# A change to a kernel

A Trainium2 kernel in raw Bass. Each change is traced through the code before it is run; then its result is given, and at the end why.

## The inputs

From the reference program:

~~~python
kernel_name = 'mk_adj_resnorm_d2_adj_r2_fd17ea'
_drawn_inputs = setup_inputs
def setup_inputs(seed: int=0):
    np.random.seed(seed)
    _w = jnp.asarray
    def _rec_inputs():
        import jax
        import jax.numpy as jnp
        _gk = jax.random.key(seed)
        x = -0.000125 + 0.9999 * jax.random.normal(jax.random.fold_in(_gk, 1), (8, 1024, 256), jnp.float32)
        _a = jax.random.bernoulli(jax.random.fold_in(_gk, 2), 0.00390625, (1024, 1024))
        _af = _a.astype(jnp.float32)
        adj = _af
        return (x, adj)
    x, adj = _rec_inputs()
    def _L0_gnn_setup():
        import jax, jax.numpy as jnp
        import numpy as np
        ALPHA = 0.2
        key = jax.random.key(seed)
        k0, k1, k2, k3 = jax.random.split(key, 4)
        B, N, C, F = (64, 512, 256, 256)
        x = jax.random.normal(k0, (B, N, C), dtype=jnp.float32)
        W = jax.random.normal(k1, (C, F), dtype=jnp.float32) * (1.414 / np.sqrt(C + F))
        a = jax.random.normal(k2, (2 * F, 1), dtype=jnp.float32) * (1.414 / np.sqrt(2 * F + 1))
        beta = jnp.ones((1,), dtype=jnp.float32)
        mask = (jax.random.uniform(k3, (N, N)) < 0.3).astype(jnp.float32)
        return {'x': x, 'W': W, 'a': a, 'beta': beta, 'mask': mask}
    _L0_gnn_all = _L0_gnn_setup()
    _L0_gnn_in = {k: v for k, v in _L0_gnn_all.items() if k in ('W', 'a', 'beta')}
    del _L0_gnn_all
    def _L1_gnn_setup():
        import jax, jax.numpy as jnp
        import numpy as np
        B, N, F_IN, F_OUT = (16, 1024, 256, 256)
        key = jax.random.key(seed)
        k1, k2, k3 = jax.random.split(key, 3)
        x = jax.random.normal(k1, (B, N, F_IN), dtype=jnp.float32)
        adj = jax.random.uniform(k2, (N, N), dtype=jnp.float32)
        bound = np.sqrt(6.0 / F_OUT)
        weight = jax.random.uniform(k3, (F_IN, F_OUT), dtype=jnp.float32, minval=-bound, maxval=bound)
        bias = jnp.zeros((F_OUT,), dtype=jnp.float32)
        return {'x': x, 'adj': adj, 'weight': weight, 'bias': bias}
    _L1_gnn_all = _L1_gnn_setup()
    _L1_gnn_in = {k: v for k, v in _L1_gnn_all.items() if k in ('weight', 'bias')}
    del _L1_gnn_all
    return {'x': x, 'adj': adj, 'L0_gnn_W': _L0_gnn_in['W'], 'L0_gnn_a': _L0_gnn_in['a'], 'L0_gnn_beta': _L0_gnn_in['beta'], 'L1_gnn_weight': _L1_gnn_in['weight'], 'L1_gnn_bias': _L1_gnn_in['bias']}
def setup_inputs(seed=0):
    import zlib
    import numpy as np
    out = dict(_drawn_inputs(seed))
    spreads = {'L1_gnn_bias': (0.0, 0.1)}
    factors = {'L0_gnn_a': 6.23}
    for name, (base, spread) in spreads.items():
        noise = np.random.default_rng([zlib.crc32(name.encode()), seed]).standard_normal(out[name].shape)
        drawn = base * np.exp(spread * noise) if base else spread * noise
        out[name] = jnp.asarray(drawn.astype(out[name].dtype))
    for name, factor in factors.items():
        out[name] = (out[name] * factor).astype(out[name].dtype)
    return out
~~~

## The kernel

This version passes the check below. Parts that the changes do not touch are left out, as marked.

~~~python
from contextlib import ExitStack
import concourse.bass as bass
import concourse.mybir as mybir
F32 = mybir.dt.float32
F32R = mybir.dt.float32r
ALU = mybir.AluOpType
ACT = mybir.ActivationFunctionType
AXX = mybir.AxisListType.X
P = 128
B, N, D = 8, 1024, 256
T = N // P
C = D // P
NT = B * T
PAIRS = T // 2
HALF = T // 2 * P
# ... lines 16 to 23 stand in the diff
        def sb(name, shape, dt=F32):
            return ctx.enter_context(nc.sbuf_tensor(name, shape, dt))
        def pb(name):
# ... lines 27 to 32 stand in the diff
        w0_hi = sb("w0_hi", [P, C, D], F32R)
        w0_lo = sb("w0_lo", [P, C, D], F32R)
        w1_hi = sb("w1_hi", [P, C, D], F32R)
        w1_lo = sb("w1_lo", [P, C, D], F32R)
        ident = sb("ident", [P, P])
        beta_ident = sb("beta_ident", [P, P])
        bias_bc = sb("bias_bc", [P, D])
        beta_bc = sb("beta_bc", [P, 1])
# ... lines 41 to 47 stand in the diff
        rest_any = sb("rest_any", [P, T])
# ... lines 49 to 92 stand in the diff
        bank_mix = pb("bank_mix")
        bank_acc = [pb(f"bank_acc{i}") for i in range(4)]
        x_in = [sem(f"x_in{s}") for s in range(XS // 2)]
        out_done = [sem(f"out_done{s}") for s in range(XS // 2)]
        xT_in = [sem(f"xT_in{q}") for q in range(2)]
        adj_in = [sem(f"adj_in{t}") for t in range(T)]
        adjT_in = [sem(f"adjT_in{k}") for k in range(2)]
# ... lines 100 to 102 left out
        v_done, w0_rounded, w1_rounded, w_split = sem("v_done"), sem("w0_rounded"), sem("w1_rounded"), sem("w_split")
# ... lines 104 to 107 left out
        deg_done, deg_clamped, deg_rooted, dis_ready = (
            sem("deg_done"), sem("deg_clamped"), sem("deg_rooted"), sem("dis_ready"))
        x_rounded, x_split = sem("x_rounded"), sem("x_split")
        h_done, h_rounded, h_split = sem("h_done"), sem("h_rounded"), sem("h_split")
        s_ready, s2row_done, s2b_ready = sem("s_ready"), sem("s2row_done"), sem("s2b_ready")
        z_ready, leaky_done, max_done, negmax_done = (
            sem("z_ready"), sem("leaky_done"), sem("max_done"), sem("negmax_done"))
        exp_done, prob_ready = sem("exp_done"), sem("prob_ready")
        pt_done, pt_rounded, pt_split = sem("pt_done"), sem("pt_rounded"), sem("pt_split")
        att_done, eu_done, em_done, elu_done = sem("att_done"), sem("eu_done"), sem("em_done"), sem("elu_done")
        r_done, stats_done, mv_done, ve_done = sem("r_done"), sem("stats_done"), sem("mv_done"), sem("ve_done")
# ... lines 119 to 126 stand in the diff
        def wait(eng, signal, count):
            if not isinstance(count, int) or count > 0:
                eng.wait_ge(signal, count)
        def live(b, t, shift=0):
            return not isinstance(b, int) or 0 <= T * b + t + shift < NT
        def batch_live(b):
            return not isinstance(b, int) or 0 <= b < B
        def steps(eng, step):
# ... lines 135 to 138 left out
                    for t in range(T):
                        step(b, half, u, t)
# ... lines 141 to 146 stand in the diff
            return (T * u + t + shift) % XS
        def adjT_step(b, t):
            k = T * b + t + 1 if isinstance(b, int) else -1
            return k if 0 <= k < T else None
        def deg_steps(b, t):
            g = T * b + t if isinstance(b, int) else T
# ... lines 153 to 155 left out
        def _(sp):
            def load_xT(b, q):
                m = b * PAIRS + q
                wait(sp, h_done, m - 1)
                sp.dma_start(xT_sb[:, q % 2, :, :], xT[m]).then_inc(xT_in[q % 2], 16)
            def load_x(b, u, q):
                s = slot(u, 2 * q)
                sp.dma_start(x1[:, s:s + 2, :], x[b * PAIRS + q]).then_inc(x_in[s // 2], 16)
            def round_(b, half_before, u):
                for c, q in ((b + 1, 2), (b + 1, 3), (b + 2, 0), (b + 2, 1)):
                    if batch_live(c):
                        load_xT(c, q)
# ... lines 168 to 174 stand in the diff
                    if batch_live(b - 1) and batch_live(b + 1):
                        sp.wait_ge(out_done[s // 2], (half_before + 1) * 16)
                        load_x(b + 1, 1 - u, q)
            load_xT(0, 0)
            sp.dma_start(w0_raw, W0).then_inc(w0_in, 16)
            sp.dma_start(a_bc, a.to_broadcast([P, 2 * D])).then_inc(a_in, 16)
            load_xT(0, 1)
            sp.dma_start(beta_bc[:, :], beta.to_broadcast([P, 1])).then_inc(beta_in, 16)
# ... lines 183 to 207 left out
            with sp.Fori(0, (B - 4) // 2) as i:
# ... lines 209 to 211 left out
                round_(b, (b - 1) // 2, b % 2)
            for s in range(XS // 2):
# ... lines 214 to 246 stand in the diff
                    one = slice(k, k + 1)
                    pool.wait_ge(ve_done, n)
                    pool.tensor_tensor(rstd[:, one], var_eps[:, one], neg_half[:, 0:1], ALU.pow).then_inc(rstd_done, 1)
                    pool.wait_ge(rstd_done, n)
                    pool.tensor_tensor(mean_rstd[:, one], mv[:, k, 0:1], rstd[:, one],
                                       ALU.mult).then_inc(mean_rstd_done, 1)
                    pool.wait_ge(mean_rstd_done, n)
                    pool.tensor_tensor(shift[:, one], mean_rstd[:, one], neg_one[:, 0:1],
# ... lines 255 to 278 stand in the diff
            act.wait_ge(w0_in, 16)
# ... lines 280 to 289 stand in the diff
                    s = slot(u, 2 * q + i)
# ... lines 291 to 296 stand in the diff
                act.wait_ge(s2row_done, b * 2 + i + 1)
                nc.scalar.activation(s2b[:, i * HALF:(i + 1) * HALF], bank_mix[:, :], ACT.Copy).then_inc(s2b_ready, 1)
            for q in range(PAIRS):
                act.wait_ge(h_done, q + 1)
                nc.scalar.activation(h_hi[:, 0, 2 * q:2 * q + 2, :], bank_acc[q][:, :].rearrange(
                    "p (j d) -> p j d", j=2), ACT.Copy).then_inc(h_rounded, 1)
            act.wait_ge(w1_in, 16)
# ... lines 304 to 318 stand in the diff
                    round_h(b + 1, 1 - u, t)
                if batch_live(b + 1) and t == 5:
# ... lines 321 to 337 stand in the diff
                        nc.scalar.activation(pt_hi[:, 4 * i:4 * i + 4, :], bank_pt[i][:, :].rearrange(
                            "p (k q) -> p k q", k=4), ACT.Copy).then_inc(pt_rounded, 1)
                if live(b, t, -1):
                    k, s = (t - 1) % SR, slot(u, t, -1)
                    act.wait_ge(shift_done, n)
                    nc.scalar.activation(x1[:, s, :], x1[:, s, :], ACT.Identity, scale=rstd[:, k:k + 1],
                                         bias=shift[:, k:k + 1]).then_inc(x1_ready, 1)
                if batch_live(b - 1) and t >= 4:
                    normalize_out(b - 1, 1 - u, t - 4)
                if live(b, t, 3):
                    tz = (t + 3) % T
# ... lines 349 to 361 stand in the diff
                    nc.scalar.activation(adjT_raw[k % 2], adjT_lo[:, k, :].bitcast(F32), ACT.Abs,
                                         accum_out=rest_sum[:, k:k + 1]).then_inc(adjT_checked, 1)
            steps(act, step)
        @block.vector
        def _(dve):
            dve.memset(row_max[:, :], 0.0)
            dve.wait_ge(w0_in, 16)
            dve.wait_ge(a_in, 16)
            for c in range(C):
                for j in range(2):
                    last = dve.tensor_tensor_reduce(out=products[:, 2 * c + j, :], in0=w0_raw[:, c, :], in1=a_bc[:, j * D:(j + 1) * D],
                                                    scale=1.0, scalar=0.0, op0=ALU.mult, op1=ALU.add,
                                                    accum_out=v12[:, c, j:j + 1])
            last.then_inc(v_done, 1)
            dve.wait_ge(w0_rounded, 1)
            dve.tensor_tensor(w0_lo[:, :, :], w0_raw, w0_hi[:, :, :].bitcast(F32), ALU.subtract).then_inc(w_split, 1)
# ... lines 378 to 412 stand in the diff
                    k = (t + 2) % ZR
                    dve.wait_ge(z_ready, n + 3)
                    dve.scalar_tensor_tensor(out=score[:, k, :], in0=score[:, k, :], scalar=SLOPE,
                                             in1=score[:, k, :], op0=ALU.mult, op1=ALU.max).then_inc(leaky_done, 1)
                if live(b, t, -1):
                    k = (t - 1) % SR
                    dve.bn_aggr(mv[:, k, :], stats[:, k, :]).then_inc(mv_done, 1)
                    if live(b, t, 2):
                        dve.wait_ge(leaky_done, n + 3)
                    dve.wait_ge(mv_done, n)
                    dve.tensor_scalar(var_eps[:, k:k + 1], mv[:, k, 1:2], EPS, None, ALU.add).then_inc(ve_done, 1)
                if live(b, t, 1):
                    k, m = (t + 1) % SR, (t + 1) % T
                    dve.wait_ge(exp_done, n + 2)
# ... lines 427 to 434 stand in the diff
                    m = (t + 2) % T
                    if isinstance(b, int) and n + 2 < T:
                        dve.wait_ge(adj_in[m], 16)
                    if not live(b, t, -1):
                        dve.wait_ge(leaky_done, n + 3)
                    dve.tensor_tensor_reduce(out=score[:, k % ZR, :], in0=score[:, k % ZR, :], in1=adj_sb[:, m, :],
                                             scale=1.0, scalar=-3.4e38, op0=ALU.mult, op1=ALU.max,
# ... lines 442 to 448 stand in the diff
                                    bank_att[:, D:D + 4].rearrange("p (j v) -> p j v", v=2)).then_inc(s_ready, 1)
                if live(b, t, 2):
                    k = (t + 2) % SR
                    dve.wait_ge(max_done, n + 3)
# ... lines 453 to 462 stand in the diff
                        dve.tensor_tensor(pt_lo[:, 4 * i:4 * i + 4, :], bank_pt[i][:, :].rearrange(
                            "p (k q) -> p k q", k=4), pt_hi[:, 4 * i:4 * i + 4, :].bitcast(F32),
                            ALU.subtract).then_inc(pt_split, 1)
# ... lines 466 to 473 stand in the diff
                    dve.bn_stats(stats[:, k, :], x1[:, slot(u, t), :]).then_inc(stats_done, 1)
                if out_pair:
                    for i in range(2):
                        dve.bn_aggr(o_mv[:, i, :], o_stats[:, i, :]).then_inc(omv_done, 1)
# ... lines 478 to 484 stand in the diff
                    dve.tensor_copy(adjT_hi[:, k, :], adjT_raw[k % 2]).then_inc(adjT_rounded, 1)
                    dve.wait_ge(adjT_rounded, k + 1)
                    dve.tensor_tensor(adjT_lo[:, k, :], adjT_raw[k % 2], adjT_hi[:, k, :].bitcast(F32),
                                      ALU.subtract).then_inc(adjT_split, 1)
                for m in deg_steps(b, t):
                    dve.wait_ge(adj_in[m], 16)
                    dve.reduce_sum(deg[:, m:m + 1], adj_sb[:, m, :], AXX).then_inc(deg_done, 1)
                i = deg_group(b, t)
                if i is not None:
                    cols = slice(4 * i, 4 * i + 4)
# ... lines 495 to 498 left out
                if i is not None:
                    cols = slice(4 * i, 4 * i + 4)
                    dve.wait_ge(deg_rooted, i + 1)
                    dve.tensor_tensor(dis[:, cols], dis[:, cols], deg_pos[:, cols], ALU.mult).then_inc(dis_ready, 1)
                if isinstance(b, int) and T * b + t == T - 1:
# ... lines 504 to 506 left out
                    dve.reduce_max(rest_max[:, :], bank_mix[0:1, 0:T], AXX).then_inc(rest_max_done, 1)
                    dve.wait_ge(rest_max_done, 1)
                    dve.tensor_scalar(need_rest[:, :], rest_max[:, :], 0.0, None, ALU.is_gt).then_inc(need_rest_ready, 1)
# ... lines 510 to 519 stand in the diff
            dve.wait_ge(beta_in, 16)
            dve.tensor_scalar(beta_ident[:, :], ident[:, :], beta_bc[:, :], None, ALU.mult).then_inc(beta_done, 1)
            steps(dve, step)
        @block.tensor
        def _(pe):
            def product(bank, lhs, rhs, pieces, first=True, last=True, skip=False):
                passes = [(l, r, p) for p in pieces for l, r in ((0, 0), (0, 1), (1, 0))]
                for j, (l, r, p) in enumerate(passes):
# ... lines 528 to 542 stand in the diff
                    at = s_at + 2 * j
                    for c in range(C):
                        pe.matmul(bank_s[:, at:at + 2], xT_sb[:, q % 2, c, cols], v12[:, c, :],
# ... lines 546 to 552 stand in the diff
            def s2_rows(b, par, i):
                if i == 0:
                    pe.wait_ge(s_ready, b * PAIRS + PAIRS)
                for j in range(4):
                    mm = pe.transpose(bank_mix[:, j * P:(j + 1) * P],
                                      s12[:, par, 4 * i + j, 1:2].to_broadcast([P, P]), ident[:, :])
                mm.then_inc(s2row_done, 1)
            def attend(u, i):
                return product(bank_att[:, 0:D], [lambda k, p=p: p[:, k, :] for p in (pt_hi, pt_lo)],
                               [lambda k, h=h: h[:, u, k, 0:D] for h in (h_hi, h_lo)],
# ... lines 563 to 657 stand in the diff
                    loaded.append(pe.value_load(need_rest[0:1, 0:1], min_val=0, max_val=1))
# ... lines 659 to 685 left out
~~~

## The check

Each version is built for the chip and then run in the instruction-level simulator with its race detector on. The run must end, and the outputs must be finite and agree with the reference within bounds. A version can fail by a data race, a semaphore race, a deadlock, NaN or inf, wrong values, a read of memory that it has not written, or a refusal by the build. The simulator fills memory that was never written with NaN and refuses most reads of bytes that still belong to an earlier tile.

## Change 1, to the kernel above

~~~diff
--- before.py
+++ after.py
@@ -16,8 +16,8 @@
 SLOPE = 0.2
 EPS = 1e-5
 TINY = 1.2e-38
-ZR = 4
-SR = 4
+ZR = 2
+SR = 2
 XS = 2 * T
 def build(nc, x, xT, adj, adjT, W0, a, beta, W1, bias, out):
     with ExitStack() as ctx:
@@ -27,6 +27,8 @@
             return ctx.enter_context(nc.psum_tensor(name, [P, 512], F32))
         def sem(name):
             return ctx.enter_context(nc.semaphore(name))
+        def rings(columns):
+            return [columns[:, i, :] for i in range(columns.shape[1])]
         adj_sb = sb("adj_sb", [P, T, N])
         adjT_hi = sb("adjT_hi", [P, T, N], F32R)
         adjT_lo = sb("adjT_lo", [P, T, N], F32R)
@@ -41,7 +43,7 @@
         deg = sb("deg", [P, T])
         deg_pos = sb("deg_pos", [P, T])
         dis = sb("dis", [P, T])
-        neg_half = sb("neg_half", [P, T])
+        neg_half = sb("neg_half", [P, T // 2])
         neg_one = sb("neg_one", [P, 2])
         ones = sb("ones", [P, 1])
         rest_sum = sb("rest_sum", [P, T])
@@ -49,44 +51,34 @@
         rest_max = sb("rest_max", [1, 1])
         need_rest = sb("need_rest", [1, 1], mybir.dt.int32)
         xT_sb = sb("xT_sb", [P, 2, C, 2 * P])
-        xs_hi = sb("xs_hi", [P, 2, C, 2 * P], F32R)
-        xs_lo = sb("xs_lo", [P, 2, C, 2 * P], F32R)
+        xs_hi = sb("xs_hi", [P, C, 2 * P], F32R)
+        xs_lo = sb("xs_lo", [P, C, 2 * P], F32R)
         h_hi = sb("h_hi", [P, 2, T, D], F32R)
         h_lo = sb("h_lo", [P, 2, T, D], F32R)
         s12 = sb("s12", [P, 2, T, 2])
         s2b = sb("s2b", [P, N])
         score = sb("score", [P, ZR, N])
-        row_max = sb("row_max", [P, SR])
-        neg_max = sb("neg_max", [P, SR])
-        row_sum = sb("row_sum", [P, SR])
-        inv_sum = sb("inv_sum", [P, SR])
+        prob = sb("prob", [P, N])
         pt_hi = sb("pt_hi", [P, T, P], F32R)
         pt_lo = sb("pt_lo", [P, T, P], F32R)
-        whole = sb("whole", [P, D])
-        whole_h = sb("whole_h", [P, 2, D])
-        elu = sb("elu", [P, 2, D])
+        elu = sb("elu", [P, D])
+        (row_max, neg_max, row_sum, inv_sum, var_eps, rstd, mean_rstd, shift) = rings(
+            sb("per_row", [P, 8, SR]))
+        o_var_eps, o_rstd, o_mean_rstd, o_shift = rings(sb("o_per_row", [P, 4, 2]))
         stats = sb("stats", [P, SR, 6])
         mv = sb("mv", [P, SR, 2])
-        var_eps = sb("var_eps", [P, SR])
-        rstd = sb("rstd", [P, SR])
-        mean_rstd = sb("mean_rstd", [P, SR])
-        shift = sb("shift", [P, SR])
         x1 = sb("x1", [P, XS, D])
-        x1t_hi = sb("x1t_hi", [P, C * P], F32R)
-        x1t_lo = sb("x1t_lo", [P, C * P], F32R)
-        sup_hi = sb("sup_hi", [P, 2, D], F32R)
-        sup_lo = sb("sup_lo", [P, 2, D], F32R)
+        x1s_hi = sb("x1s_hi", [P, 2, D], F32R)
+        x1s_lo = sb("x1s_lo", [P, 2, D], F32R)
+        gt_hi = sb("gt_hi", [P, 2, C, HALF], F32R)
+        gt_lo = sb("gt_lo", [P, 2, C, HALF], F32R)
         o_stats = sb("o_stats", [P, 2, 6])
         o_mv = sb("o_mv", [P, 2, 2])
-        o_var_eps = sb("o_var_eps", [P, 2])
-        o_rstd = sb("o_rstd", [P, 2])
-        o_mean_rstd = sb("o_mean_rstd", [P, 2])
-        o_shift = sb("o_shift", [P, 2])
         v12 = sb("v12", [P, C, 2])
-        w0_raw = score[:, 3, 0:C * D].rearrange("p (c d) -> p c d", c=C)
-        a_bc = score[:, 3, C * D:C * D + 2 * D]
-        w1_raw = score[:, 2, 0:C * D].rearrange("p (c d) -> p c d", c=C)
-        products = score[:, 1, :].rearrange("p (v d) -> p v d", v=2 * C)
+        w0_raw = s2b[:, 0:C * D].rearrange("p (c d) -> p c d", c=C)
+        a_bc = s2b[:, C * D:C * D + 2 * D]
+        w1_raw = score[:, 1, 0:C * D].rearrange("p (c d) -> p c d", c=C)
+        products = prob[:, :].rearrange("p (v d) -> p v d", v=2 * C)
         adjT_raw = [x1[:, T + 4 * k:T + 4 * k + 4, :].rearrange("p s d -> p (s d)") for k in range(2)]
         bank_pt = [pb("bank_pt0"), pb("bank_pt1")]
         bank_att = pb("bank_att")
@@ -119,8 +111,9 @@
         rstd_done, x1_ready, x1b_done = sem("rstd_done"), sem("x1_ready"), sem("x1b_done")
         mean_rstd_done, shift_done = sem("mean_rstd_done"), sem("shift_done")
         omean_rstd_done, oshift_done = sem("omean_rstd_done"), sem("oshift_done")
-        x1t_done, x1t_rounded, x1t_split = sem("x1t_done"), sem("x1t_rounded"), sem("x1t_split")
-        sup_done, sup_rounded, sup_split = sem("sup_done"), sem("sup_rounded"), sem("sup_split")
+        x1s_done = sem("x1s_done")
+        x1s_rounded, x1s_split, x1s_used = sem("x1s_rounded"), sem("x1s_split"), sem("x1s_used")
+        gt_rounded, gt_split, product_done = sem("gt_rounded"), sem("gt_split"), sem("product_done")
         acc_done, r2_done, ostats_done, omv_done, ove_done, orstd_done, result_ready = (
             sem("acc_done"), sem("r2_done"), sem("ostats_done"), sem("omv_done"), sem("ove_done"),
             sem("orstd_done"), sem("result_ready"))
@@ -141,6 +134,8 @@
             for b in (B - 1, B):
                 for t in range(T):
                     step(b, b // 2, b % 2, t)
+        def x0_part(buffer, q):
+            return buffer[:, q // 2, :, q % 2 * 2 * P:(q % 2 + 1) * 2 * P]
         def deg_group(b, t):
             return {-1: 0, 2: 1}.get(T * b + t) if isinstance(b, int) else None
         def slot(u, t, shift=0):
@@ -168,7 +163,7 @@
                 for q in range(PAIRS):
                     s = slot(1 - u, 2 * q)
                     if batch_live(b - 1):
-                        sp.wait_ge(result_ready, (b - 1) * PAIRS + q + 1)
+                        sp.wait_ge(result_ready, (b - 1) * PAIRS + q + 2)
                         sp.dma_start(out[(b - 1) * PAIRS + q], x1[:, s:s + 2, :]).then_inc(out_done[s // 2], 16)
                 for q in range(PAIRS):
                     s = slot(1 - u, 2 * q)
@@ -214,33 +209,45 @@
                 sp.wait_ge(out_done[s], 16 * (B // 2))
         @block.gpsimd
         def _(pool):
-            pool.memset(neg_half[:, :], -0.5)
-            pool.memset(neg_one[:, :], -1.0)
+            pool.memset(neg_half[:, :], -0.5).then_inc(omean_rstd_done, 1)
+            pool.memset(neg_one[:, :], -1.0).then_inc(result_ready, 1)
             pool.memset(ones[:, :], 1.0)
             pool.memset(ident[:, :], 0.0).then_inc(const_done, 1)
             pool.wait_ge(const_done, 1)
             pool.affine_select(out=ident[:, :], in_=ident[:, :], compare_op=ALU.not_equal, fill=1.0, base=0,
                                pattern=[[-1, P]], channel_multiplier=1).then_inc(const_done, 1)
             pool.wait_ge(const_done, 2)
-            def rest_of_h(b, par, q):
-                pool.wait_ge(h_rounded, b * PAIRS + q + 1)
-                pool.tensor_tensor(h_lo[:, par, 2 * q:2 * q + 2, :], whole_h[:, :, :],
-                                   h_hi[:, par, 2 * q:2 * q + 2, :].bitcast(F32), ALU.subtract).then_inc(h_split, 1)
+            def rest_of_x(b, q):
+                pool.wait_ge(x_rounded, b * PAIRS + q + 1)
+                pool.tensor_tensor(xs_lo[:, :, :], xT_sb[:, q % 2, :, :], xs_hi[:, :, :].bitcast(F32),
+                                   ALU.subtract).then_inc(x_split, 1)
             def step(b, half, u, t):
                 n = b * T + t
+                if batch_live(b + 1) and t == 0:
+                    rest_of_x(b + 1, 0)
                 if live(b, t, -2):
-                    pool.wait_ge(x1t_rounded, n - 1)
-                    pool.tensor_tensor(x1t_lo[:, :], whole[:, :], x1t_hi[:, :].bitcast(F32),
-                                       ALU.subtract).then_inc(x1t_split, 1)
+                    k, s = (t - 2) % T, slot(u, t, -2)
+                    wait(pool, x1s_used, n - 3)
+                    if isinstance(b, int) and n in (2, 6):
+                        pool.wait_ge(dis_ready, n // 4 + 1)
+                    pool.wait_ge(x1_ready, n - 1)
+                    if live(b, t, -1):
+                        pool.wait_ge(r_done, n)
+                    pool.tensor_tensor(elu[:, :], x1[:, s, :], dis[:, k:k + 1].to_broadcast([P, D]),
+                                       ALU.mult).then_inc(x1s_done, 1)
+                    pool.wait_ge(x1s_rounded, n - 1)
+                    pool.wait_ge(x1s_done, n - 1)
+                    pool.tensor_tensor(x1s_lo[:, t % 2, :], elu[:, :], x1s_hi[:, t % 2, :].bitcast(F32),
+                                       ALU.subtract).then_inc(x1s_split, 1)
                 if batch_live(b - 1) and t >= 4:
                     m = (b - 1) * PAIRS + t - 3
-                    wait(pool, result_ready, m - 1)
+                    pool.wait_ge(result_ready, m)
                     pool.wait_ge(ove_done, m)
                     pool.tensor_tensor(o_rstd[:, :], o_var_eps[:, :], neg_half[:, 0:2], ALU.pow).then_inc(orstd_done, 1)
                     pool.wait_ge(orstd_done, m)
                     pool.tensor_tensor(o_mean_rstd[:, :], o_mv[:, :, 0], o_rstd[:, :],
                                        ALU.mult).then_inc(omean_rstd_done, 1)
-                    pool.wait_ge(omean_rstd_done, m)
+                    pool.wait_ge(omean_rstd_done, m + 1)
                     pool.tensor_tensor(o_shift[:, :], o_mean_rstd[:, :], neg_one[:, :], ALU.mult).then_inc(oshift_done, 1)
                 if live(b, t, -1):
                     k = (t - 1) % SR
@@ -255,24 +262,22 @@
                                        ALU.mult).then_inc(shift_done, 1)
                 if live(b, t, -2):
                     s = slot(u, t, -2)
-                    pool.wait_ge(sup_rounded, n - 1)
-                    pool.tensor_tensor(sup_lo[:, t % 2, :], whole[:, :], sup_hi[:, t % 2, :].bitcast(F32),
-                                       ALU.subtract).then_inc(sup_split, 1)
                     if isinstance(b, int) and n == 2:
                         pool.wait_ge(bias_in, 16)
+                    pool.wait_ge(x1s_split, n - 1)
                     pool.tensor_tensor(x1[:, s, :], x1[:, s, :], bias_bc[:, :], ALU.add).then_inc(x1b_done, 1)
                 if live(b, t):
                     s = slot(u, t)
                     pool.wait_ge(x_in[s // 2], (half + 1) * 16)
                     pool.wait_ge(elu_done, n + 1)
-                    pool.tensor_tensor(x1[:, s, :], x1[:, s, :], elu[:, t % 2, :], ALU.add).then_inc(r_done, 1)
-                if batch_live(b + 1) and t < 4:
-                    rest_of_h(b + 1, 1 - u, t)
+                    pool.tensor_tensor(x1[:, s, :], x1[:, s, :], elu[:, :], ALU.add).then_inc(r_done, 1)
+                if batch_live(b + 1) and t < 3:
+                    rest_of_x(b + 1, t + 1)
                 i = deg_group(b, t)
                 if i is not None:
                     cols = slice(4 * i, 4 * i + 4)
                     pool.wait_ge(deg_clamped, i + 1)
-                    pool.tensor_tensor(dis[:, cols], deg[:, cols], neg_half[:, cols], ALU.pow).then_inc(deg_rooted, 1)
+                    pool.tensor_tensor(dis[:, cols], deg[:, cols], neg_half[:, :], ALU.pow).then_inc(deg_rooted, 1)
             steps(pool, step)
         @block.scalar
         def _(act):
@@ -280,10 +285,8 @@
             nc.scalar.activation(w0_hi[:, :, :], w0_raw, ACT.Copy).then_inc(w0_rounded, 1)
             def round_h(b, par, q):
                 act.wait_ge(h_done, b * PAIRS + q + 1)
-                pair = bank_mix[:, :].rearrange("p (j d) -> p j d", j=2)
-                nc.scalar.activation(h_hi[:, par, 2 * q:2 * q + 2, :], pair, ACT.Copy)
-                wait(act, h_split, b * PAIRS + q)
-                nc.scalar.activation(whole_h[:, :, :], pair, ACT.Copy).then_inc(h_rounded, 1)
+                nc.scalar.activation(h_hi[:, par, 2 * q:2 * q + 2, :], bank_mix[:, :].rearrange(
+                    "p (j d) -> p j d", j=2), ACT.Copy).then_inc(h_rounded, 1)
             def normalize_out(b, u, q):
                 act.wait_ge(oshift_done, b * PAIRS + q + 1)
                 for i in range(2):
@@ -291,6 +294,13 @@
                     last = nc.scalar.activation(x1[:, s, :], x1[:, s, :], ACT.Identity,
                                                 scale=o_rstd[:, i:i + 1], bias=o_shift[:, i:i + 1])
                 last.then_inc(result_ready, 1)
+            def round_gt(b, i):
+                if i == 0:
+                    act.wait_ge(acc_done, b + 1)
+                else:
+                    act.wait_ge(x1s_used, b * T + T)
+                for c in range(C):
+                    nc.scalar.activation(gt_hi[:, i, c, :], bank_acc[2 * i + c][:, :], ACT.Copy).then_inc(gt_rounded, 1)
             def copy_s2(b, i):
                 if i == 0:
                     wait(act, z_ready, b * T)
@@ -304,15 +314,23 @@
             nc.scalar.activation(w1_hi[:, :, :], w1_raw, ACT.Copy).then_inc(w1_rounded, 1)
             def step(b, half, u, t):
                 n = b * T + t
+                if batch_live(b + 1) and t == 5:
+                    copy_s2(b + 1, 0)
                 if live(b, t, -2):
-                    act.wait_ge(x1t_done, n - 1)
-                    nc.scalar.activation(x1t_hi[:, :], bank_mix[:, 0:D], ACT.Copy)
-                    wait(act, sup_split, n - 2)
-                    nc.scalar.activation(whole[:, :], bank_mix[:, 0:D], ACT.Copy).then_inc(x1t_rounded, 1)
+                    k, s = (t - 2) % T, slot(u, t, -2)
+                    if isinstance(b, int) and n in (2, 6):
+                        act.wait_ge(dis_ready, n // 4 + 1)
+                    wait(act, x1s_used, n - 3)
+                    act.wait_ge(x1_ready, n - 1)
+                    nc.scalar.activation(x1s_hi[:, t % 2, :], x1[:, s, :], ACT.Copy,
+                                         scale=dis[:, k:k + 1]).then_inc(x1s_rounded, 1)
+                if batch_live(b - 1) and t == 2:
+                    round_gt(b - 1, 0)
                 if live(b, t, 1):
                     k = (t + 1) % SR
+                    wait(act, pt_done, n * 2 + 2)
                     act.wait_ge(negmax_done, n + 2)
-                    nc.scalar.activation(score[:, k % ZR, :], score[:, k % ZR, :], ACT.Exp,
+                    nc.scalar.activation(prob[:, :], score[:, k % ZR, :], ACT.Exp,
                                          bias=neg_max[:, k:k + 1],
                                          accum_out=row_sum[:, k:k + 1]).then_inc(exp_done, 1)
                 if batch_live(b + 1) and t < 4:
@@ -321,17 +339,13 @@
                     copy_s2(b + 1, 1)
                 if live(b, t):
                     act.wait_ge(att_done, n + 1)
-                    wait(act, r_done, n - 1)
-                    nc.scalar.activation(elu[:, t % 2, :], bank_att[:, 0:D], ACT.Exp,
+                    wait(act, r_done, n)
+                    if live(b, t, -2):
+                        act.wait_ge(x1s_split, n - 1)
+                    nc.scalar.activation(elu[:, :], bank_att[:, 0:D], ACT.Exp,
                                          scale=inv_sum[:, t % SR:t % SR + 1]).then_inc(eu_done, 1)
-                if live(b, t, -2):
-                    k = (t - 2) % T
-                    act.wait_ge(sup_done, n - 1)
-                    if isinstance(b, int) and n in (2, 6):
-                        act.wait_ge(dis_ready, n // 4 + 1)
-                    nc.scalar.activation(sup_hi[:, t % 2, :], bank_mix[:, 0:D], ACT.Copy, scale=dis[:, k:k + 1])
-                    nc.scalar.activation(whole[:, :], bank_mix[:, 0:D], ACT.Copy,
-                                         scale=dis[:, k:k + 1]).then_inc(sup_rounded, 1)
+                if batch_live(b - 1) and t == 2:
+                    round_gt(b - 1, 1)
                 if live(b, t, 1):
                     for i in range(2):
                         act.wait_ge(pt_done, n * 2 + 3 + i)
@@ -349,13 +363,11 @@
                     par = u if t + 3 < T else 1 - u
                     if tz == 0:
                         act.wait_ge(s2b_ready, b * 2 + 4)
-                    if isinstance(b, int) and n in (-1, 0):
+                    if isinstance(b, int) and n == -2:
                         act.wait_ge(w_split, 2)
-                    wait(act, pt_done, n * 2)
+                    wait(act, exp_done, n + 2)
                     nc.scalar.activation(score[:, (t + 3) % ZR, :], s2b[:, :], ACT.Identity,
                                          bias=s12[:, par, tz, 0:1]).then_inc(z_ready, 1)
-                if batch_live(b + 1) and t == 4:
-                    copy_s2(b + 1, 0)
                 k = adjT_step(b, t)
                 if k is not None:
                     act.wait_ge(adjT_split, k + 1)
@@ -378,35 +390,40 @@
             def split_x(b, q):
                 m = b * PAIRS + q
                 dve.wait_ge(xT_in[q % 2], (b * 2 + q // 2 + 1) * 16)
-                wait(dve, h_done, m - 1)
-                dve.tensor_copy(xs_hi[:, q % 2, :, :], xT_sb[:, q % 2, :, :]).then_inc(x_rounded, 1)
-                dve.wait_ge(x_rounded, m + 1)
-                dve.tensor_tensor(xs_lo[:, q % 2, :, :], xT_sb[:, q % 2, :, :],
-                                  xs_hi[:, q % 2, :, :].bitcast(F32), ALU.subtract).then_inc(x_split, 1)
-            def rest_of_h0(q):
-                dve.wait_ge(h_rounded, q + 1)
-                dve.tensor_tensor(h_lo[:, 0, 2 * q:2 * q + 2, :], bank_acc[q][:, :].rearrange("p (j d) -> p j d", j=2),
-                                  h_hi[:, 0, 2 * q:2 * q + 2, :].bitcast(F32), ALU.subtract).then_inc(h_split, 1)
-            def residual(b, u, i):
-                dve.wait_ge(x1b_done, b * T + T)
-                dve.wait_ge(acc_done, b * 2 + i + 1)
-                for j in range(4 * i, 4 * i + 4):
-                    s = slot(u, j)
-                    dve.scalar_tensor_tensor(out=x1[:, s, :], in0=bank_acc[j // 2][:, (j % 2) * D:(j % 2 + 1) * D],
-                                             scalar=dis[:, j:j + 1], in1=x1[:, s, :], op0=ALU.mult,
+                if isinstance(b, int) and b == 0:
+                    dve.tensor_copy(x0_part(gt_hi, q), xT_sb[:, q % 2, :, :]).then_inc(x_rounded, 1)
+                    dve.wait_ge(x_rounded, m + 1)
+                    dve.tensor_tensor(x0_part(gt_lo, q), xT_sb[:, q % 2, :, :],
+                                      x0_part(gt_hi, q).bitcast(F32), ALU.subtract).then_inc(x_split, 1)
+                else:
+                    dve.wait_ge(h_done, m)
+                    dve.tensor_copy(xs_hi[:, :, :], xT_sb[:, q % 2, :, :]).then_inc(x_rounded, 1)
+            def rest_of_h(b, par, q, bank):
+                dve.wait_ge(h_rounded, b * PAIRS + q + 1)
+                dve.tensor_tensor(h_lo[:, par, 2 * q:2 * q + 2, :], bank[:, :].rearrange("p (j d) -> p j d", j=2),
+                                  h_hi[:, par, 2 * q:2 * q + 2, :].bitcast(F32), ALU.subtract).then_inc(h_split, 1)
+            def rest_of_gt(b, i):
+                for c in range(C):
+                    dve.wait_ge(gt_rounded, b * 4 + 2 * i + c + 1)
+                    dve.tensor_tensor(gt_lo[:, i, c, :], bank_acc[2 * i + c][:, :], gt_hi[:, i, c, :].bitcast(F32),
+                                      ALU.subtract).then_inc(gt_split, 1)
+            def residual(b, u, q):
+                if q == 0:
+                    dve.wait_ge(x1b_done, b * T + T)
+                dve.wait_ge(product_done, b * PAIRS + q + 1)
+                for j in range(2):
+                    m = 2 * q + j
+                    s = slot(u, m)
+                    dve.scalar_tensor_tensor(out=x1[:, s, :], in0=bank_mix[:, j * D:(j + 1) * D],
+                                             scalar=dis[:, m:m + 1], in1=x1[:, s, :], op0=ALU.mult,
                                              op1=ALU.add).then_inc(r2_done, 1)
             def step(b, half, u, t):
                 n = b * T + t
                 out_pair = batch_live(b - 1) and 3 <= t < 7
                 if batch_live(b + 1) and t == 0:
                     split_x(b + 1, 0)
-                if out_pair:
-                    for i in range(2):
-                        s = slot(1 - u, 2 * (t - 3) + i)
-                        dve.wait_ge(r2_done, b * T - T + 2 * (t - 3) + i + 1)
-                        dve.bn_stats(o_stats[:, i, :], x1[:, s, :]).then_inc(ostats_done, 1)
-                if batch_live(b - 1) and t == 3:
-                    residual(b - 1, 1 - u, 1)
+                if batch_live(b - 1) and t == 2:
+                    rest_of_gt(b - 1, 0)
                 if live(b, t, -1):
                     dve.wait_ge(stats_done, n)
                 if live(b, t, 2):
@@ -427,8 +444,8 @@
                     dve.reciprocal(inv_sum[:, k:k + 1], row_sum[:, k:k + 1])
                     if isinstance(b, int) and n == -1:
                         dve.wait_ge(beta_done, 1)
-                    dve.scalar_tensor_tensor(out=score[:, k % ZR, m * P:(m + 1) * P], in0=beta_ident[:, :],
-                                             scalar=row_sum[:, k:k + 1], in1=score[:, k % ZR, m * P:(m + 1) * P],
+                    dve.scalar_tensor_tensor(out=prob[:, m * P:(m + 1) * P], in0=beta_ident[:, :],
+                                             scalar=row_sum[:, k:k + 1], in1=prob[:, m * P:(m + 1) * P],
                                              op0=ALU.mult, op1=ALU.add).then_inc(prob_ready, 1)
                 if live(b, t, 2):
                     k = (t + 2) % SR
@@ -442,7 +459,7 @@
                                              accum_out=row_max[:, k:k + 1]).then_inc(max_done, 1)
                 if live(b, t):
                     dve.wait_ge(eu_done, n + 1)
-                    dve.tensor_scalar(elu[:, t % 2, :], elu[:, t % 2, :], 1.0, -1.0,
+                    dve.tensor_scalar(elu[:, :], elu[:, :], 1.0, -1.0,
                                       ALU.min, ALU.add).then_inc(em_done, 1)
                 if batch_live(b + 1) and live(b, t) and t < 4:
                     dve.tensor_copy(s12[:, 1 - u, 2 * t:2 * t + 2, :],
@@ -453,10 +470,12 @@
                     dve.tensor_scalar(neg_max[:, k:k + 1], row_max[:, k:k + 1], -1.0, None,
                                       ALU.mult).then_inc(negmax_done, 1)
                 if live(b, t):
-                    e = elu[:, t % 2, :]
+                    e = elu[:, :]
                     dve.wait_ge(em_done, n + 1)
                     dve.scalar_tensor_tensor(out=e, in0=bank_att[:, 0:D], scalar=inv_sum[:, t % SR:t % SR + 1],
                                              in1=e, op0=ALU.mult, op1=ALU.max).then_inc(elu_done, 1)
+                if batch_live(b + 1) and t < 4:
+                    rest_of_h(b + 1, 1 - u, t, bank_mix)
                 if live(b, t, 1):
                     for i in range(2):
                         dve.wait_ge(pt_rounded, n * 2 + 3 + i)
@@ -466,8 +485,14 @@
                 if batch_live(b + 1) and t < 3:
                     split_x(b + 1, t + 1)
                 if out_pair:
-                    wait(dve, omean_rstd_done, b * PAIRS - PAIRS + t - 3)
-                    dve.wait_ge(ostats_done, b * T - T + 2 * (t - 3) + 2)
+                    q = t - 3
+                    residual(b - 1, 1 - u, q)
+                    for i in range(2):
+                        s = slot(1 - u, 2 * q + i)
+                        dve.wait_ge(r2_done, b * T - T + 2 * q + i + 1)
+                        dve.bn_stats(o_stats[:, i, :], x1[:, s, :]).then_inc(ostats_done, 1)
+                    dve.wait_ge(omean_rstd_done, b * PAIRS - PAIRS + q + 1)
+                    dve.wait_ge(ostats_done, b * T - T + 2 * q + 2)
                 if live(b, t):
                     k = t % SR
                     dve.wait_ge(r_done, n + 1)
@@ -478,7 +503,7 @@
                     dve.wait_ge(omv_done, b * T - T + 2 * (t - 3) + 2)
                     dve.tensor_scalar(o_var_eps[:, :], o_mv[:, :, 1], EPS, None, ALU.add).then_inc(ove_done, 1)
                 if batch_live(b - 1) and t == 2:
-                    residual(b - 1, 1 - u, 0)
+                    rest_of_gt(b - 1, 1)
                 k = adjT_step(b, t)
                 if k is not None:
                     dve.wait_ge(adjT_in[k % 2], 16 * (k // 2 + 1))
@@ -510,10 +535,10 @@
             for q in range(PAIRS):
                 split_x(0, q)
                 if q:
-                    rest_of_h0(q - 1)
+                    rest_of_h(0, 0, q - 1, bank_acc[q - 1])
             dve.wait_ge(h_done, PAIRS)
             dve.tensor_copy(s12[:, 0, :, :], bank_mix[:, 0:2 * T].rearrange("p (j v) -> p j v", v=2)).then_inc(s_ready, PAIRS)
-            rest_of_h0(PAIRS - 1)
+            rest_of_h(0, 0, PAIRS - 1, bank_acc[PAIRS - 1])
             dve.wait_ge(w1_rounded, 1)
             dve.tensor_tensor(w1_lo[:, :, :], w1_raw, w1_hi[:, :, :].bitcast(F32), ALU.subtract).then_inc(w_split, 1)
             dve.wait_ge(const_done, 2)
@@ -528,15 +553,7 @@
                     mm = pe.matmul(bank, lhs[l](p), rhs[r](p), start=first and j == 0,
                                    stop=last and j == len(passes) - 1, skip_group_check=skip)
                 return mm
-            def mix_taken_before(b, u, t):
-                n = b * T + t
-                if batch_live(b + 1) and t == 5:
-                    pe.wait_ge(s2b_ready, b * 2 + 3)
-                elif live(b, t, -3):
-                    pe.wait_ge(sup_rounded, n - 2)
-                elif batch_live(b + 1) and 1 <= t < 4:
-                    pe.wait_ge(h_rounded, b * PAIRS + PAIRS + t)
-            def make_h(b, q, bank, bank_s, s_at, s_first):
+            def make_h(b, q, parts, bank, bank_s, s_at, s_first):
                 pe.wait_ge(x_split, b * PAIRS + q + 1)
                 for j in range(2):
                     cols = slice(j * P, (j + 1) * P)
@@ -546,7 +563,7 @@
                                   start=s_first and c == 0, stop=c == C - 1, skip_group_check=not s_first)
                 for j in range(2):
                     cols = slice(j * P, (j + 1) * P)
-                    x_parts = [lambda c, s=s: s[:, q % 2, c, cols] for s in (xs_hi, xs_lo)]
+                    x_parts = [lambda c, s=s: s[:, c, cols] for s in parts]
                     mm = product(bank[:, j * D:(j + 1) * D], x_parts,
                                  [lambda c, w=w: w[:, c, :] for w in (w0_hi, w0_lo)], range(C))
                 mm.then_inc(h_done, 1)
@@ -563,95 +580,94 @@
                                range(4 * i, 4 * i + 4), first=i == 0, last=i == 1)
             def accumulate(par, k, i, need_rest_value):
                 def one_pass(l, r, first=False, last=False):
-                    for j in range(4 * i, 4 * i + 4):
-                        mm = pe.matmul(bank_acc[j // 2][:, (j % 2) * D:(j % 2 + 1) * D],
-                                       l[:, k, j * P:(j + 1) * P], r[:, par, :],
-                                       start=first and k == 0 and j % 2 == 0, stop=last and k == T - 1,
-                                       skip_group_check=True)
+                    for c in range(C):
+                        mm = pe.matmul(bank_acc[2 * i + c][:, :], l[:, par, c * P:(c + 1) * P],
+                                       r[:, k, i * HALF:(i + 1) * HALF], start=first and k == 0,
+                                       stop=last and k == T - 1)
                     return mm
-                one_pass(adjT_hi, sup_hi, first=True)
+                one_pass(x1s_hi, adjT_hi, first=True)
                 if need_rest_value is None:
-                    one_pass(adjT_lo, sup_hi)
+                    one_pass(x1s_hi, adjT_lo)
                 else:
                     with pe.If(need_rest_value != 0):
-                        one_pass(adjT_lo, sup_hi)
-                mm = one_pass(adjT_hi, sup_lo, last=True)
-                if k == T - 1:
-                    mm.then_inc(acc_done, 1)
+                        one_pass(x1s_hi, adjT_lo)
+                mm = one_pass(x1s_lo, adjT_hi, last=True)
+                return mm
+            def times_w1(q):
+                for j in range(2):
+                    cols = slice((q % 2 * 2 + j) * P, (q % 2 * 2 + j + 1) * P)
+                    mm = product(bank_mix[:, j * D:(j + 1) * D],
+                                 [lambda c, g=g: g[:, q // 2, c, cols] for g in (gt_hi, gt_lo)],
+                                 [lambda c, w=w: w[:, c, :] for w in (w1_hi, w1_lo)], range(C))
+                mm.then_inc(product_done, 1)
             pe.wait_ge(v_done, 1)
             pe.wait_ge(w_split, 1)
             for q in range(PAIRS):
-                make_h(0, q, bank_acc[q], bank_mix, 4 * q, True)
+                make_h(0, q, [x0_part(g, q) for g in (gt_hi, gt_lo)], bank_acc[q], bank_mix, 4 * q, True)
             pe.wait_ge(const_done, 2)
             loaded = []
             def rest_flag(b):
                 return None if isinstance(b, int) and b < 1 else loaded[0]
             def step(b, half, u, t):
                 n = b * T + t
-                if live(b, t, -2):
-                    mix_taken_before(b, u, t)
-                    pe.wait_ge(x1_ready, n - 1)
-                    s = slot(u, t, -2)
-                    for c in range(C):
-                        mm = pe.transpose(bank_mix[:, c * P:(c + 1) * P], x1[:, s, c * P:(c + 1) * P], ident[:, :])
-                    mm.then_inc(x1t_done, 1)
+                if live(b, t, -3):
+                    k = (t - 3) % T
+                    if k == 0:
+                        wait(pe, gt_split, b * 4)
+                    accumulate((t - 1) % 2, k, 1, rest_flag(b)).then_inc(x1s_used, 1)
+                if batch_live(b + 1) and t == 5:
+                    if isinstance(b, int) and b == 0:
+                        pe.wait_ge(h_split, 2 * PAIRS)
+                    wait(pe, r2_done, b * T - T + 4)
+                    s2_rows(b + 1, 1 - u, 0)
                 if live(b, t):
                     if t == 0:
                         pe.wait_ge(h_split, b * PAIRS + PAIRS)
                     wait(pe, elu_done, n)
                     pe.wait_ge(pt_split, n * 2 + 1)
                     attend(u, 0)
-                if batch_live(b + 1) and t in (0, 1, 2, 3, 5):
-                    if live(b, t, -2):
-                        pe.wait_ge(x1t_rounded, n - 1)
-                    else:
-                        mix_taken_before(b, u, t)
-                    if t < 4:
-                        make_h(b + 1, t, bank_mix, bank_att, D, False)
-                    else:
-                        s2_rows(b + 1, 1 - u, 1)
+                if batch_live(b + 1) and t < 4:
+                    if t > 0:
+                        pe.wait_ge(h_split, b * PAIRS + PAIRS + t)
+                    make_h(b + 1, t, [xs_hi, xs_lo], bank_mix, bank_att, D, False)
+                if batch_live(b + 1) and t == 5:
+                    pe.wait_ge(s2b_ready, b * 2 + 3)
+                    s2_rows(b + 1, 1 - u, 1)
                 if live(b, t):
                     pe.wait_ge(pt_split, n * 2 + 2)
                     attend(u, 1).then_inc(att_done, 1)
-                if batch_live(b + 1) and t in (0, 1, 2, 3, 5):
-                    if t < 4:
-                        pe.wait_ge(h_rounded, b * PAIRS + PAIRS + t + 1)
-                    else:
+                if batch_live(b - 1) and 3 <= t < 7:
+                    q = t - 3
+                    if batch_live(b + 1) and t == 3:
+                        pe.wait_ge(h_split, b * PAIRS + 2 * PAIRS)
+                    elif batch_live(b + 1) and t == 5:
                         pe.wait_ge(s2b_ready, b * 2 + 4)
-                if live(b, t, -2):
-                    if isinstance(b, int) and n == 2:
-                        pe.wait_ge(w_split, 2)
-                    pe.wait_ge(x1t_split, n - 1)
-                    product(bank_mix[:, 0:D],
-                            [lambda c, s=s: s[:, c * P:(c + 1) * P] for s in (x1t_hi, x1t_lo)],
-                            [lambda c, w=w: w[:, c, :] for w in (w1_hi, w1_lo)], range(C)).then_inc(sup_done, 1)
+                    elif t > 3:
+                        pe.wait_ge(r2_done, b * T - T + 2 * q)
+                    if q % 2 == 0:
+                        pe.wait_ge(gt_split, b * 4 - 2 + q)
+                    times_w1(q)
                 if live(b, t, 1):
                     pe.wait_ge(prob_ready, n + 2)
                     for i in range(2):
                         for j in range(4):
                             k = 4 * i + j
-                            mm = pe.transpose(bank_pt[i][:, j * P:(j + 1) * P],
-                                              score[:, (t + 1) % ZR, k * P:(k + 1) * P], ident[:, :])
+                            mm = pe.transpose(bank_pt[i][:, j * P:(j + 1) * P], prob[:, k * P:(k + 1) * P],
+                                              ident[:, :])
                         mm.then_inc(pt_done, 1)
-                k = (t - 3) % T
-                if live(b, t, -3):
-                    if isinstance(b, int) and n - 3 < T:
+                if live(b, t, -2):
+                    k = (t - 2) % T
+                    if isinstance(b, int) and n - 2 < T:
                         pe.wait_ge(adjT_split, k + 1)
                     if k == 0:
-                        wait(pe, r2_done, b * T - T + 4)
-                    pe.wait_ge(sup_split, n - 2)
-                    accumulate((t - 1) % 2, k, 0, rest_flag(b))
-                if batch_live(b + 1) and t == 4:
-                    if live(b, t, -2):
-                        pe.wait_ge(sup_rounded, n - 1)
-                    s2_rows(b + 1, 1 - u, 0)
-                if live(b, t, -3):
-                    if k == 0:
-                        wait(pe, r2_done, b * T - T + 8)
-                    accumulate((t - 1) % 2, k, 1, rest_flag(b))
+                        wait(pe, gt_split, b * 4 - 2)
+                    pe.wait_ge(x1s_split, n - 1)
+                    mm = accumulate(t % 2, k, 0, rest_flag(b))
+                    if k == T - 1:
+                        mm.then_inc(acc_done, 1)
                 if isinstance(b, int) and n == T - 1:
                     pe.wait_ge(rest_any_done, 1)
-                    pe.wait_ge(sup_rounded, n - 1)
+                    pe.wait_ge(s2b_ready, 4)
                     pe.matmul(bank_mix[0:1, 0:T], ones[:, :], rest_any[:, :], start=True,
                               stop=True).then_inc(rest_count_done, 1)
                     pe.wait_ge(need_rest_ready, 1)
~~~

### Trace

1. The diff, hunk by hunk.
 - `ZR`, `SR` go 4→2. `rings` packs eight per-row columns and four output columns.
 - `neg_half` narrows to 4. `xs_*` lose their double buffer. `prob` is new, `elu` is single, `whole*`, `x1t_*`, `sup_*` go, and `x1s_*`, `gt_*` come. `w0_raw`/`a_bc` move to `s2b`, `w1_raw` to score slot 1, `products` to `prob`.
 - Semaphores `x1s_*`, `gt_*`, `product_done` are new. `x0_part` is new.
 - SP: the `result_ready` count is raised by one.
 - Pool: memsets prime two semaphores; it now makes `xs_lo` and `x1s_lo`.
 - ACT: `round_gt`, `x1s_hi`, exp into `prob`, `copy_s2(…,0)` moved to t==5, `z` waits `exp_done`.
 - DVE: `rest_of_h`, `rest_of_gt`, `residual` per pair from `bank_mix`.
 - PE: `accumulate` computes a transposed product, `times_w1` follows, and the `bank_mix` waits are rewritten.

2. Space per partition. adj and adjT take 96 KiB, weights 8, ident/beta_ident/bias 2, xT 4, xs 4, h 32, s2b 4, score 8, prob 4, pt 8, elu 1, x1 16, x1s 4, gt 16. That is 207 KiB = 211968 B. The small tensors are s12 128, five [P,8] tensors 160, per_row 64, o_per_row 32, stats and o_stats 96, mv and o_mv 32, v12 16, neg_half 16, neg_one 8, and four scalars 16: 568 B. The total is 212536. The Trainium skill's SBUF page gives 224 − 16 = 208 KiB = 212992. Rounding each small tensor up to 32 B makes them 800 B, so 212768. It fits either way. PSUM remains 2+1+1+4 = 8 banks.

3. Startup aliases. Does `copy_s2(0,0)` overwrite `w0_raw` too early? It waits `s2row_done` 1. PE gets there after `v_done`, `w_split` 1 and `s_ready` 4, so both DVE readers are finished, and so is the ACT reader, since DVE waits `w0_rounded` before it raises `w_split`. `w1_raw` is score slot 1: `z` row 1 runs at n=-2 and waits `w_split` 2. `products` sits in `prob`; the first exp comes at n=-1, downstream of `v_done`. The x0 parts fill disjoint 256-column pieces of `gt`: q=0 gives [0,0:256], q=3 gives [1,256:512]. `round_gt(0,0)` comes at b=1, long after ACT waited `h_done` 4.

4. Score ring. At step t ACT does exp of row t+1 (slot (t+1)%2), then `z` of row t+3 in the same slot after `exp_done` n+2. DVE works on row t+2 in the other slot after `z_ready` n+3. `prob`: exp waits `pt_done` 2n+2, the transposes of row t. n=-1: 0, skipped; n=0: 2; n=63: live fails. Those transposes follow `prob_ready` n+1, so reuse of `row_sum` is covered too.

5. Other two-slot columns. `var_eps`/`mv` for row t-1 replace row t-3, read by Pool at step t-2. DVE waited `r_done` n at step t-1, which Pool issues after waiting `rstd_done` and `mean_rstd_done` for that row. `rstd`/`shift` replace values ACT read for row t-3; Pool waits `x1_ready` n-1, row t-2, first. `neg_max` follows `exp_done` n+2, and `inv_sum` of row t-1 was released by `eu_done` n for ACT's read and by `r_done` n, which follows `elu_done` n, for DVE's own read.

6. Single `elu`. Pool's product for row t-2 is written after `r_done` n, and the subtraction ends with `x1s_split` n-1; ACT's exp waits both. At n=64 the `r_done` 64 wait remains. At n=65 it is dropped, but `x1_ready` 64 implies shift, stats and `r_done` of row 63. The x1s slot t%2 was last read for row t-4, whose `x1s_used` count is n-3, exactly what is waited. The i=1 half one step later uses (t-1)%2, the same slot. The bias add waits `x1s_split`, and Pool had waited `x1s_rounded`, so both readers of x1 are done.

7. xs single buffer. `split_x` m waits `h_done` m, the prior product. Pool then waits `x_rounded` m+1, and PE waits `x_split` m+1. For t=0, m=4: DVE waits 4, Pool 5, PE 5. Can two engines raising `x_split` be a semaphore race? DVE's fourth increment precedes PE's `h_done` 4, which precedes `x_rounded` 5 and Pool's increment. They are ordered.

8. Primed counts. `result_ready` is 1 from Pool. The first output has m=1 and Pool waits 1; ACT raises it to 2 after `oshift_done`; SP waits (b-1)*4+q+2 = 2. `omean_rstd_done`: DVE waits 1, Pool waits m+1 = 2. At q=1 DVE waits 2, supplied by Pool in the same step from the previous `ove_done`, with no cycle.

9. Values of the new product. `lhsT` is x1s [node, channel], `rhs` is adjT [node, 512 outputs], so `bank_acc[2i+c]` holds channel chunk c transposed for output half i. Each bank has one group; `start` falls on k=0 of the first pass only. `times_w1(q)` takes 128-column slices (q%2*2+j) of half q//2, hence output tile 2q+j. Scaling before W1 is algebraically equal to scaling after. The f32r high and low parts are kept through both products. 512 fp32 columns fill exactly one bank.

10. `bank_acc` turnover at batch b. At t=1, i=0 k=7 raises `acc_done` to b. At t=2 the head's i=1 k=7 raises `x1s_used` to 8b; ACT rounds banks 0,1, DVE raises `gt_split` to 4b-2, and PE starts i=0 k=0 after that count. ACT rounds banks 2,3 after `x1s_used` 8b, DVE reaches 4b, and PE's i=1 k=0 at t=3 waits 4b. DVE reads each bank only after that bank's `gt_rounded`, so no ACT/DVE collision. At b=8 t=1, row 63 still gives `acc_done` 8.

11. `bank_mix`, middle batch. t=0..3: `make_h`, ACT copy, DVE `rest_of_h`; PE waits `h_split` 4b+4+t for t>0. t=3: `h_split` 4b+8 before `times_w1(0)`. t=4: `r2_done` 8b-6. t=5: `r2_done` 8b-4, rows, `s2b_ready` 2b+3, rows, 2b+4, `times_w1(2)`. t=6: `r2_done` 8b-2. Next t=0: is q=3's reader done? DVE waited its own `r2_done` at t=6 before the later `elu_done` and `x_rounded` that PE depends on. For b=0, `h_split` 8 guards t=5, and `s2b_ready` 4 guards the count matmul at n=7. For b=-1, t=5 `s_ready` 4 guards it.

12. Could t=5 or t=3 deadlock? At t=5 ACT first waits `s2row_done`; PE's head needs DVE step 4's residual, fed by PE step 4, and `x1s_split` from Pool step 4. ACT's `z_ready` (b+1)*8 was reached at t=4. At t=3 PE waits `h_split` before its transposes; DVE issues `rest_of_h` before its `pt_rounded` wait, and ACT issues `round_h` before `att_done`. Every edge points backward. `gt` is rewritten only after `product_done`, through DVE and ACT's `oshift_done`.

13. Dis and adjacency: n=2 waits `dis_ready` 1, n=6 waits 2; Pool roots group 1 at the end of step 2, before it needs it. Up to n=7 PE waits `adjT_split` k+1 for k=n-2, produced at n-3; the last two rows stand behind its `rest_any_done` wait at n=7, which follows `adjT_checked` 8. `neg_half[:, :]` is [P,4] against four columns.

14. Nothing found stays open. The start range of `steps` and some SP lines are left out, but moving a call from t==4 to t==5 only relaxes the former. The riskiest new access is the shared single `elu`, closed by `act.wait_ge(x1s_split, n - 1)` and `pool.wait_ge(r_done, n)`; the second is the narrow space margin. The forecast is a pass.

Verdict before the run: it passes the check (chance of passing: 84 in 100).

### Result

The version passed the check.

## Why change 1 passed

A near version deadlocked:

~~~text
DeadlockException: Deadlock detected!
simulate(): machine quiescent with 7 timeline(s) still parked — deadlock:
  Core 0: PE waits for DVE, DVE waits for ACT, ACT waits for PE.
  The program has branches, so an instruction said to be still to come may never run.
  Core 0: PE is stuck at I-4517 (EventSemaphore, just before kernel.py:553): h_split (Sem154) is 11 and must be >= 12. DVE I-2586 (TensorTensor, kernel.py:403) adds 1 on each pass of its loop, and DVE is stuck in that loop at I-2714; 7 more instructions would add to it.
[cut]
~~~

From that version to this one:

~~~diff
--- before.py
+++ after.py
@@ -475,4 +475,6 @@
                     dve.scalar_tensor_tensor(out=e, in0=bank_att[:, 0:D], scalar=inv_sum[:, t % SR:t % SR + 1],
                                              in1=e, op0=ALU.mult, op1=ALU.max).then_inc(elu_done, 1)
+                if batch_live(b + 1) and t < 4:
+                    rest_of_h(b + 1, 1 - u, t, bank_mix)
                 if live(b, t, 1):
                     for i in range(2):
@@ -483,6 +485,4 @@
                 if batch_live(b + 1) and t < 3:
                     split_x(b + 1, t + 1)
-                if batch_live(b + 1) and t < 4:
-                    rest_of_h(b + 1, 1 - u, t, bank_mix)
                 if out_pair:
                     q = t - 3
~~~

The tightest point is step t=3 of a middle batch, where one `bank_mix` serves `make_h` and then `times_w1(0)`. Before `times_w1(0)`, PE runs `pe.wait_ge(h_split, b * PAIRS + 2 * PAIRS)`, and its transposes of the next probability row come only after that. DVE supplies this count with `rest_of_h(b + 1, 1 - u, t, bank_mix)`. In the passing version that call stands before the `pt_rounded` waits of its step. It needs ACT's `round_h`, which ACT issues before its wait for `att_done` and before `act.wait_ge(pt_done, n * 2 + 3 + i)`. It also stands behind DVE's wait for `eu_done`, which needs `att_done`, but PE issues `attend(u, 1).then_inc(att_done, 1)` before this `h_split` wait.

The near version put the call after those waits. Its message reports `h_split` at 11 with 12 needed. At b=1 the prologue gave 4, batch 0 gave 4 and t=0 to 2 gave 3, so the missing increment is that of t=3. The message names the PE wait and the cycle PE, DVE, ACT. From the code, the DVE wait is likely `dve.wait_ge(pt_rounded, n * 2 + 3 + i)` and the ACT wait likely `act.wait_ge(pt_done, n * 2 + 3 + i)`, which needs the transposes PE has not issued. Batch 0 escapes because `batch_live(b - 1)` is false there. The rule comes from the code and the message: a wait cannot be met by an increment that its own queue transitively holds back. The pass settles nothing about the chip.

The trace in hindsight. The forecast was right. Step 12 decided it: it names the t=3 `h_split` wait ahead of the transposes, and `rest_of_h` ahead of the `pt_rounded` wait, the very order that the near version lacks. Step 11 gives the count 4b+8, which is 12 at b=1. The result settles step 2's space doubt as far as the build goes; recounted, 212536 B, or 212768 B with padding, against about 208 KiB. Step 14's remark on where `steps` begins rested on left-out lines; the pass shows that it did no harm in the simulator.

To carry over. When a change makes one PSUM bank serve two products within a step, place the evacuation that the second product waits for ahead of any wait, on the evacuating queue, that needs work PE issues after that product.
